# A change to a kernel

A Trainium2 kernel in raw Bass. Each change is traced through the code before it is run; then its result is given, and at the end why.

## The inputs

From the reference program:

~~~python
kernel_name = 'mk_recurrent_d1_jaxref_r4_b219f5'
_drawn_inputs = setup_inputs
def setup_inputs(seed: int=0):
    np.random.seed(seed)
    _w = jnp.asarray
    def _L0_attn_setup():
        import jax, jax.numpy as jnp
        import numpy as np
        BASE_THETA = 0.5
        K_DOP = 0.2
        K_NOR = 0.15
        K_SERO = 0.1
        DIM = 256
        key = jax.random.key(seed)
        ks = jax.random.split(key, 9)
        scale = 1.0 / np.sqrt(DIM)
        x = jax.random.normal(ks[0], (2, 512, DIM), dtype=jnp.float32)
        Wq = jax.random.normal(ks[1], (DIM, DIM), dtype=jnp.float32) * scale
        bq = jnp.zeros((DIM,), dtype=jnp.float32)
        Wk = jax.random.normal(ks[2], (DIM, DIM), dtype=jnp.float32) * scale
        bk = jnp.zeros((DIM,), dtype=jnp.float32)
        Wv = jax.random.normal(ks[3], (DIM, DIM), dtype=jnp.float32) * scale
        bv = jnp.zeros((DIM,), dtype=jnp.float32)
        Wo = jax.random.normal(ks[4], (DIM, DIM), dtype=jnp.float32) * scale
        bo = jnp.zeros((DIM,), dtype=jnp.float32)
        return {'x': x, 'Wq': Wq, 'bq': bq, 'Wk': Wk, 'bk': bk, 'Wv': Wv, 'bv': bv, 'Wo': Wo, 'bo': bo}
    _L0_attn_in = _L0_attn_setup()
    def _L0_ffn_setup():
        import jax, jax.numpy as jnp
        import numpy as np
        TOP_K = 2
        key = jax.random.key(seed)
        k1, k2, k3 = jax.random.split(key, 3)
        B, S, H, E = (4, 512, 256, 8)
        x = jax.random.normal(k1, (B, S, H), dtype=jnp.float32)
        gate_w = jax.random.normal(k2, (E, H), dtype=jnp.float32) / np.sqrt(H)
        gate_b = jnp.zeros((E,), dtype=jnp.float32)
        expert_w = jax.random.normal(k3, (E, H, H), dtype=jnp.float32) / np.sqrt(H)
        expert_b = jnp.zeros((E, H), dtype=jnp.float32)
        return {'x': x, 'gate_w': gate_w, 'gate_b': gate_b, 'expert_w': expert_w, 'expert_b': expert_b}
    _L0_ffn_in = _L0_ffn_setup()
    _d = {'L0_attn_x': _L0_attn_in['x'], 'L0_attn_Wq': _L0_attn_in['Wq'], 'L0_attn_bq': _L0_attn_in['bq'], 'L0_attn_Wk': _L0_attn_in['Wk'], 'L0_attn_bk': _L0_attn_in['bk'], 'L0_attn_Wv': _L0_attn_in['Wv'], 'L0_attn_bv': _L0_attn_in['bv'], 'L0_attn_Wo': _L0_attn_in['Wo'], 'L0_attn_bo': _L0_attn_in['bo'], 'L0_ffn_gate_w': _L0_ffn_in['gate_w'], 'L0_ffn_gate_b': _L0_ffn_in['gate_b'], 'L0_ffn_expert_w': _L0_ffn_in['expert_w'], 'L0_ffn_expert_b': _L0_ffn_in['expert_b']}
    _x0 = _d['L0_attn_x']
    _d['L0_attn_x'] = jax.random.normal(jax.random.fold_in(jax.random.key(seed), 1), (1, 4096, 256), dtype=_x0.dtype)
    del _x0
    return _d
def setup_inputs(seed=0):
    import zlib
    import numpy as np
    out = dict(_drawn_inputs(seed))
    spreads = {'L0_attn_bq': (0.0, 0.8),
     'L0_attn_bk': (0.0, 0.8),
     'L0_attn_bv': (0.0, 0.342),
     'L0_attn_bo': (0.0, 0.342),
     'L0_ffn_gate_b': (0.0, 0.8),
     'L0_ffn_expert_b': (0.0, 0.8)}
    factors = {}
    for name, (base, spread) in spreads.items():
        noise = np.random.default_rng([zlib.crc32(name.encode()), seed]).standard_normal(out[name].shape)
        drawn = base * np.exp(spread * noise) if base else spread * noise
        out[name] = jnp.asarray(drawn.astype(out[name].dtype))
    for name, factor in factors.items():
        out[name] = (out[name] * factor).astype(out[name].dtype)
    return out
~~~

## The kernel

This version passes the check below. Parts that the changes do not touch are left out, as marked.

~~~python
from contextlib import ExitStack
import concourse.bass as bass
from concourse import mybir
F32 = mybir.dt.float32
F32R = mybir.dt.float32r
I32 = mybir.dt.int32
U32 = mybir.dt.uint32
ALU = mybir.AluOpType
ACT = mybir.ActivationFunctionType
AX = mybir.AxisListType
P = 128
S = 4096
D = 256
KD = D // P
E = 8
NT = S // P
GT = 2
NG = NT // GT
GW = GT * P
BANK = 512
VG = D + E
EPS = 1e-5
RSQRT_MAGIC = float(0x5F3759DF)
BATCHES = (2, 3, 5, 6)
BEND = [sum(BATCHES[:n + 1]) for n in range(len(BATCHES))]
BT = max(BATCHES) * GT
UT = 2
UR = UT * P
NU = 2 * S // UR + E - 1
XBUF = 3
REGION = S + UR
SPARE = E - 1
XROWS = E * REGION + SPARE * UR
XPARTS = (4, 12, 16)
XEND = [sum(XPARTS[:n + 1]) for n in range(len(XPARTS))]
NB = S // GW
KPC = 4
CPB = NT // KPC
NS = NB * CPB
RING = 12
EXP_LAG = 10
SHIFT_LAG = 9
PV_LAG = 12
PBUF = 2
VW = D + 2
EARLY = 7
UNITS = (0, 0, 0, 0, 0, 20, 19)
def after(engine, semaphore, count):
    if count > 0:
        engine.wait_ge(semaphore, count)
class Steps:
    def __init__(self, engine, semaphore):
        self.engine, self.semaphore, self.n = engine, semaphore, 0
    def count(self, instruction):
        self.n += 1
        instruction.then_inc(self.semaphore, 1)
    def wait(self):
        self.engine.wait_ge(self.semaphore, self.n)
    def wait_for(self, instruction):
        self.count(instruction)
        self.wait()
def passes(hi, lo, moving_hi, moving_lo):
    return ((hi, moving_hi), (hi, moving_lo), (lo, moving_hi))
def build(nc, x, wq, wk, wv, wo_t, small, gate_0, expert_rows, expert_0, bo, out):
    xs_dram = nc.dram_tensor("expert_rows_scratch", [XROWS, D], F32).ap()
    ys_dram = nc.dram_tensor("expert_out_scratch", [NU * UR, D], F32).ap()
    xt_dram = nc.dram_tensor("xn_t_scratch", [NG, 2, P, KD, GW], F32).ap()
    x2, out2 = x[0], out[0]
    ctx = ExitStack()
    with ctx:
        def sb(name, shape, dt=F32, where=ctx, side="left"):
            return where.enter_context(nc.sbuf_tensor(name, shape, dt, side=side))
        def ps(name, shape, where):
            return where.enter_context(nc.psum_tensor(name, shape, F32))
        def sem(name):
            return ctx.enter_context(nc.semaphore(name))
        ident = sb("ident", [P, P])
        k_hi = sb("k_hi", [P, KD, S], F32R)
        k_lo = sb("k_lo", [P, KD, S], F32R)
        with ExitStack() as shared:
            wq_f = sb("wq_f", [P, KD, D], F32, shared)
            wk_f = sb("wk_f", [P, KD, D], F32, shared)
        xq = [(sb("xq_hi0", [P, KD, GW], F32R), sb("xq_lo0", [P, KD, GW], F32R))]
        slot = sb("slot", [P, NT, 2], U32)
        y_row = sb("y_row", [P, NT, 2], U32)
        weight = sb("weight", [P, NT, 2])
        k_ready, k_hi_done, k_lo_done, v_lo = map(sem, ("k_ready", "k_hi_done", "k_lo_done", "v_lo"))
        st_stored = [sem(f"st_stored{f}") for f in range(NG)]
        scattered = [sem(f"scattered{b}") for b in range(len(BATCHES))]
        ones_set, counted, weighted, slots_done = map(sem, ("ones_set", "counted", "weighted", "slots_done"))
        ffn = ExitStack()
        ew_hi = sb("ew_hi", [P, KD, E * D], F32R, ffn, "right")
        with ExitStack() as shared:
            ew = sb("ew", [P, KD, E * D], F32, shared, "right")
        ew_lo = sb("ew_lo", [P, KD, E * D], F32R, ffn, "right")
        idx = sb("idx", [P, NU], F32, ffn, "right")
        count = sb("count", [P, E], F32, ffn, "right")
        ends = sb("ends", [1, E], I32, ffn, "right")
        skip = sb("skip", [P, E], F32, ffn, "right")
        zeros = sb("zeros", [P, P], F32, ffn, "right")
        table = sb("table", [1, 2, NU], I32, ffn, "right")
        ew_low, padded = sem("ew_low"), sem("padded")
        phase12 = ExitStack()
        x_all = sb("x_all", [P, NT, D], F32, phase12, "right")
        a_hi = sb("a_hi", [P, KD, D], F32R, phase12, "right")
        a_lo = sb("a_lo", [P, KD, D], F32R, phase12, "right")
        vg_hi = sb("vg_hi", [P, KD, VG], F32R, phase12, "right")
        vg_lo = sb("vg_lo", [P, KD, VG], F32R, phase12, "right")
        ew0 = sb("ew0", [P, E * D], F32, phase12, "right")
        tri = sb("tri", [P, P], F32, phase12, "right")
        ones = sb("ones", [P, P], F32, phase12, "right")
        not0 = sb("not0", [P, 1], F32, phase12, "right")
        stats = sb("stats", [P, NT, 6], F32, phase12, "right")
        total = sb("total", [P, NT], F32, phase12, "right")
        spread = sb("spread", [P, NT], F32, phase12, "right")
        var = sb("var", [P, NT], F32, phase12, "right")
        newton = sb("newton", [P, NT], F32, phase12, "right")
        rstd = sb("rstd", [P, NT], F32, phase12, "right")
        shift = sb("shift", [P, NT], F32, phase12, "right")
        rev = sb("rev", [P, 1, E], F32, phase12, "right")
        logits = sb("logits", [P, NT, E], F32, phase12, "right")
        top1 = sb("top1", [P, BT, 1], F32, phase12, "right")
        top2 = sb("top2", [P, BT, 1], F32, phase12, "right")
        rank1 = sb("rank1", [P, BT, 1], F32, phase12, "right")
        rank2 = sb("rank2", [P, BT, 1], F32, phase12, "right")
        equal = sb("equal", [P, BT, E], F32, phase12, "right")
        rest = sb("rest", [P, BT, E], F32, phase12, "right")
# ... lines 128 to 132 left out
        before = sb("before", [P, 1, E], F32, phase12, "right")
        gexp = sb("gexp", [P, BT, E + 1], F32, phase12, "right")
        gsum = sb("gsum", [P, BT, 1], F32, phase12, "right")
        ginv = sb("ginv", [P, BT, 1], F32, phase12, "right")
        ps_x = ps("ps_x", [P, 2, KD, GW], phase12)
        ps_r = ps("ps_r", [P, BANK], phase12)
        ps_a = ps("ps_a", [P, KD, D], phase12)
        EW_PARTS = [(k, slice(h, h + E * D // 2)) for k in (1, 0) for h in (0, E * D // 2)]
# ... lines 141 to 149 left out
        def group(a, f):
            return a[:, :, f * GW:(f + 1) * GW]
        def xn_transposes(pe, f):
            pe.wait_ge(xn_ready, f + 1)
            after(pe, xt_lo, f - 1)
            for t in range(GT):
                for k in range(KD):
                    tr = nc.tensor.transpose(ps_x[:, f % 2, k, t * P:(t + 1) * P],
                                             x_all[:, f * GT + t, k * P:(k + 1) * P], ident[:])
            tr.then_inc(xt_ready, 1)
        def normalise(act, f):
            part = next(n for n, end in enumerate(XEND) if f * GT < end)
            act.wait_ge(ln_done[part], 1)
            for t in range(GT):
                tile = f * GT + t
                last = nc.scalar.activation(x_all[:, tile, 1:], x_all[:, tile, 1:], ACT.Identity,
                                            scale=rstd[:, tile:tile + 1], bias=shift[:, tile:tile + 1])
            last.then_inc(xn_ready, 1)
        def xn_high(act, f):
            act.wait_ge(xt_ready, f + 1)
            nc.scalar.copy(group(k_hi, f), ps_x[:, f % 2]).then_inc(xt_hi, 1)
        def xn_low(dve, f):
            dve.wait_ge(xt_hi, f + 1)
            nc.vector.tensor_tensor(group(k_lo, f), ps_x[:, f % 2], group(k_hi, f).bitcast(F32), ALU.subtract
                                    ).then_inc(xt_lo, 1)
        def statistics(dve, tiles):
            for tile in tiles:
                part = next(n for n, end in enumerate(XEND) if tile < end)
                dve.wait_ge(x_part[part], 16)
                nc.vector.bn_stats(stats[:, tile, :], x_all[:, tile, :]).then_inc(stats_done, 1)
        def layer_norm_terms(engine, unit, step, part, beside=None):
            tiles = slice(XEND[part] - XPARTS[part], XEND[part])
# ... lines 182 to 202 left out
        with nc.Block() as block:
            with ExitStack() as ph:
# ... lines 205 to 219 left out
                def load_x(engine, n):
                    tiles = slice(XEND[n] - XPARTS[n], XEND[n])
                    engine.dma_start(x_all[:, tiles, :], x2[tiles.start * P:tiles.stop * P, :].rearrange("(t p) d -> p t d", p=P)
                                     ).then_inc(x_part[n], 16)
                def rows(a):
                    return a.rearrange("(k p) n -> p k n", p=P)
                def less_first(unit, full, raw, col):
                    for k in range(KD):
                        unit.tensor_scalar(full[:, k, 1:], raw[:, k, 1:], raw[:, k, 0:1], None, ALU.subtract)
                    return unit.tensor_copy(full[:, :, 0:1], small_sb[:, :, E + col:E + col + 1])
                @block.sync
                def _(sp):
                    load_x(sp, 0)
                    sp.dma_start(wv_sb[:], rows(wv)).then_inc(v_in, 16)
                    sp.dma_start(wo_sb[:], rows(wo_t)).then_inc(o_in, 16)
                    load_x(sp, 1)
                    load_x(sp, 2)
                    sp.dma_start(wq_sb[:], rows(wq)).then_inc(qk_in, 16)
                    sp.dma_start(wk_sb[:], rows(wk)).then_inc(qk_in, 16)
                    sp.dma_start(ew0[:], expert_0.partition_broadcast(P)).then_inc(ew0_in, 16)
                    for k in (1, 0):
                        sp.dma_start(ew[:, k, :], expert_rows[k * P:(k + 1) * P, :]).then_inc(ew_in[k], 16)
                @block.gpsimd
                def _(pool):
                    nc.gpsimd.memset(ident[:], 0.0).then_inc(pool_const, 1)
                    nc.gpsimd.iota(idx_i[:], [[1, NU]], base=0, channel_multiplier=0).then_inc(pool_const, 1)
                    nc.gpsimd.memset(ones[:], 1.0).then_inc(pool_const, 1)
                    nc.gpsimd.memset(tri[:], 1.0).then_inc(pool_const, 1)
                    pool.wait_ge(pool_const, 4)
                    nc.gpsimd.affine_select(out=ident[:], in_=ident[:], compare_op=ALU.not_equal, fill=1.0, base=0,
                                            pattern=[[-1, P]], channel_multiplier=1).then_inc(pool_const, 1)
                    nc.gpsimd.affine_select(out=tri[:], in_=tri[:], compare_op=ALU.is_gt, fill=0.0, base=0,
                                            pattern=[[1, P]], channel_multiplier=-1).then_inc(pool_const, 1)
                    layer_norm_terms(pool, nc.gpsimd, Steps(pool, ln_steps[1]), 1)
# ... lines 254 to 268 left out
                def _(act):
                    act.dma_start(small_sb[:], small).then_inc(small_in, 16)
                    act.dma_start(gw0[:], gate_0.partition_broadcast(P)).then_inc(gate_in, 16)
                    act.dma_start(bo_sb[:], bo).then_inc(o_in, 16)
                    normalise(act, 0)
                    xn_high(act, 0)
                    normalise(act, 1)
                    act.wait_ge(v_product, 1)
                    nc.scalar.copy(vg_hi[:, :, 0:D], ps_b[:]).then_inc(v_high, 1)
                @block.vector
                def _(dve):
# ... lines 280 to 292 left out
                    def fold_values():
                        dve.wait_ge(v_in, 16)
                        dve.wait_ge(small_in, 16)
                        less_first(nc.vector, wv_f, wv_sb, 2).then_inc(v_folded, 1)
# ... lines 297 to 316 left out
            A_STEP = 11
            ENDS_STEP = NG + 3
            def load_queries(sp, j):
                after(sp, scores, CPB * (j - 1))
                for n, part in enumerate(xq[j % 2]):
                    sp.dma_start(part[:].bitcast(F32), xt_dram[j, n]).then_inc(xq_loaded[j % 2], 16)
            def ps_k(g):
                return ps_v[:, g // 2 % 2, g % 2].rearrange("p (k n) -> p k n", k=KD)
            @block.sync
            def _(sp):
                def pad(first_row):
                    sp.dma_start(xs_dram[first_row, :].rearrange("(p t) d -> p (t d)", t=UT).rearrange("p (c n) -> p c n", n=P),
                                 zeros[:].rearrange("p (o n) -> p o n", o=1).broadcast_to([P, UT * D // P, P])
                                 ).then_inc(padded, 16)
# ... lines 331 to 344 left out
            def _(pool):
                layer_norm_terms(pool, nc.gpsimd, Steps(pool, ln_steps[2]), 2)
                for b, end in enumerate(BEND):
# ... lines 348 to 358 left out
                    for tile in range((end - BATCHES[b]) * GT, end * GT):
                        for n in range(2):
                            pool.indirect_dma_start(xs_dram[:, :], bass.IndirectOffsetOnAxis(slot[:, tile, n:n + 1], 0),
                                                    x_all[:, tile, :], None).then_inc(scattered[b], 16)
            @block.tensor
            def _(pe):
# ... lines 365 to 387 left out
                def ranks(b):
                    n = BATCHES[b] * GT
                    pe.wait_ge(both_done, b + 1)
                    after(pe, cum_done, b)
                    out = ps_r[:, 0:BT * E].rearrange("p (t e) -> p t e", e=E)
                    nc.tensor.matmul(out[:, 0:n], ones[:], before[:].broadcast_to([P, n, E]), start=True, stop=False)
                    for back in range(1, n):
                        nc.tensor.matmul(out[:, 0:n], ones[:], both[:, BT - back:BT - back + n], start=False, stop=False)
                    nc.tensor.matmul(out[:, 0:n], tri[:], both[:, BT:BT + n], start=False, stop=True).then_inc(rank_ready, 1)
# ... lines 397 to 425 left out
            def _(act):
                def split_v(f):
                    act.wait_ge(vg_ready, f + 1)
                    nc.scalar.copy(vals[:, f * GT:(f + 1) * GT, 0:D], ps_v[:, f % 2, :, 0:D])
                    nc.scalar.copy(logits[:, f * GT:(f + 1) * GT, :], ps_v[:, f % 2, :, D:VG]).then_inc(v_hi, 1)
                def split_k(g):
                    act.wait_ge(k_ready, g + 1)
                    act.wait_ge(st_stored[g], 32)
                    nc.scalar.copy(group(k_hi, g), ps_k(g)).then_inc(k_hi_done, 1)
                def expert_high(n):
                    k, half = EW_PARTS[n]
                    act.wait_ge(ew_diff, n + 1)
                    nc.scalar.copy(ew_hi[:, k, half], ew[:, k, half]).then_inc(ew_high, 1)
                def gate_exp(b):
                    n = BATCHES[b] * GT
                    act.wait_ge(diff_ready, b + 1)
                    nc.scalar.activation(gexp[:, 0:n], gexp[:, 0:n], ACT.Exp).then_inc(gexp_ready, 1)
# ... lines 443 to 450 left out
                for f in range(2, 2 * NG):
# ... lines 452 to 457 left out
                    if f == A_STEP + 1:
                        act.wait_ge(a_product, 1)
                        nc.scalar.copy(a_hi[:], ps_a[:]).then_inc(a_high, 1)
                    if f < NG:
                        split_v(f)
# ... lines 463 to 469 left out
            def _(dve):
                gate = Steps(dve, gate_steps)
                def split_v(f):
                    dve.wait_ge(v_hi, f + 1)
                    nc.vector.tensor_tensor(vals[:, f * GT:(f + 1) * GT, VW:VW + D], ps_v[:, f % 2, :, 0:D],
                                            vals[:, f * GT:(f + 1) * GT, 0:D].bitcast(F32), ALU.subtract
                                            ).then_inc(v_lo, 1)
                def split_k(g):
                    dve.wait_ge(k_hi_done, g + 1)
                    nc.vector.tensor_tensor(group(k_lo, g), ps_k(g), group(k_hi, g).bitcast(F32), ALU.subtract
                                            ).then_inc(k_lo_done, 1)
                def expert_diff(n):
                    k, half = EW_PARTS[n]
                    dve.wait_ge(ew0_in, 16)
                    dve.wait_ge(ew_in[k], 16)
                    nc.vector.scalar_tensor_tensor(ew[:, k, half], ew0[:, half], not0[:] if k == 0 else -1.0, ew[:, k, half],
                                                   ALU.mult, ALU.add).then_inc(ew_diff, 1)
                def expert_low(n):
                    k, half = EW_PARTS[n]
                    dve.wait_ge(ew_high, n + 1)
                    nc.vector.tensor_tensor(ew_lo[:, k, half], ew[:, k, half], ew_hi[:, k, half].bitcast(F32),
                                            ALU.subtract).then_inc(ew_low, 1)
                def batch(b):
                    n = BATCHES[b] * GT
                    return n, slice(BEND[b] * GT - n, BEND[b] * GT)
                def pick_first(b):
                    n, tiles = batch(b)
                    dve.wait_ge(v_hi, BEND[b])
                    after(dve, diff_ready, b)
                    gate.wait_for(nc.vector.tensor_reduce(top1[:, 0:n], logits[:, tiles], AX.X, ALU.max))
# ... lines 500 to 532 left out
                def logit_diffs(b):
                    n, tiles = batch(b)
                    after(dve, weighted, b)
                    nc.vector.tensor_tensor(gexp[:, 0:n, E:], top2[:, 0:n], top1[:, 0:n], ALU.subtract)
                    nc.vector.tensor_tensor(gexp[:, 0:n, 0:E], logits[:, tiles], top1[:, 0:n].broadcast_to([P, n, E]),
                                            ALU.subtract).then_inc(diff_ready, 1)
                def gate_weights(b):
                    n, tiles = batch(b)
                    dve.wait_ge(gexp_ready, b + 1)
                    gate.wait_for(nc.vector.tensor_reduce(gsum[:, 0:n], gexp[:, 0:n, 0:E], AX.X, ALU.add))
                    gate.wait_for(nc.vector.reciprocal(ginv[:, 0:n], gsum[:, 0:n]))
                    nc.vector.tensor_scalar(weight[:, tiles, 0:1], ginv[:, 0:n], 0.5, None, ALU.mult)
                    nc.vector.scalar_tensor_tensor(weight[:, tiles, 1:2], gexp[:, 0:n, E:], 0.5, ginv[:, 0:n],
                                                   ALU.mult, ALU.mult).then_inc(weighted, 1)
# ... lines 547 to 557 left out
                for f in range(2, 2 * NG):
                    if f + 2 < NG:
                        xn_low(dve, f + 2)
                    if f in BEND[1:]:
                        pick_first(BEND.index(f))
                        pick_second(BEND.index(f))
                    if f - 1 in BEND[1:]:
                        slots(BEND.index(f - 1))
                    if f < NG:
                        split_v(f)
                    else:
                        split_k(f - NG)
                    if f - 1 in BEND[1:]:
                        logit_diffs(BEND.index(f - 1))
                    if f == A_STEP + 1:
                        dve.wait_ge(a_high, 1)
                        nc.vector.tensor_tensor(a_lo[:], ps_a[:], a_hi[:].bitcast(F32), ALU.subtract).then_inc(a_low, 1)
                    if f - 3 in BEND:
                        gate_weights(BEND.index(f - 3))
                    if f - NG - 1 in range(len(EW_PARTS)):
                        expert_diff(f - NG - 1)
                    if f - NG - 4 in range(len(EW_PARTS)):
                        expert_low(f - NG - 4)
                    if f == ENDS_STEP + 1:
                        dve.wait_ge(rank_ready, len(BATCHES) + 1)
                        nc.vector.tensor_copy(ends[:], ps_r[0:1, 0:E])
                        nc.vector.scalar_tensor_tensor(count[:], idx[:, 0:E], -float(REGION), ps_r[:, 0:E], ALU.mult, ALU.add
                                                       ).then_inc(counted, 1)
            phase12.close()
            att = ExitStack()
            th = sb("th", [P, KPC, GW], F32, att)
            zmax = sb("zmax", [P, KPC, GW], F32, att)
            ring = [sb(f"ring{n}", [P, KPC, GW], F32, att) for n in range(EARLY)]
            ps_s = ps("ps_s", [P, 2, KPC, GW], att)
            xr = sb("xr", [P, XBUF, UT, D], F32, ffn, "right")
            xt2_hi = sb("xt2_hi", [P, 2, KD, UR], F32R, ffn, "right")
            xt2_lo = sb("xt2_lo", [P, 2, KD, UR], F32R, ffn, "right")
            y_sb = sb("y_sb", [P, 2, UT, D], F32, ffn, "right")
            ffn_ps = ExitStack()
            ps_t = ps("ps_t", [P, 2, KD, UR], ffn_ps)
            ps_y = ps("ps_y", [P, 2, UT, D], ffn_ps)
            th_done, a_done, c_done, tz_done, b_done = map(sem, ("th_done", "a_done", "c_done", "tz_done", "b_done"))
            table_steps, table_ready = sem("table_steps"), sem("table_ready")
            xr_loaded = [sem(f"xr_loaded{n}") for n in range(XBUF)]
            y_stored = [sem("y_stored0"), sem("y_stored1")]
            t_ready, t_hi, t_lo, y_ready, y_out = map(sem, ("t_ready", "t_hi", "t_lo", "y_ready", "y_out"))
            TABLE_STEP = 2
            UEND = [sum(UNITS[:n + 1]) for n in range(EARLY)]
            def units(s):
                return range(UEND[s] - UNITS[s], UEND[s])
            third = ps_y[:].rearrange("p a t d -> p (a t) d")
            UNITS_FROM = next(s for s in range(EARLY) if UNITS[s])
            assert UNITS_FROM == 5
            def chunk_ps(s):
                return third if s in (1, 4) else ps_s[:, {2: 1, 3: 0}.get(s, s % 2)]
            def score(s):
                j, c = s // CPB, s % CPB
                for kt in range(KPC):
                    key = slice((c * KPC + kt) * P, (c * KPC + kt + 1) * P)
                    n = 0
                    for k in range(KD):
                        for left, right in passes(k_hi[:, k, key], k_lo[:, k, key],
                                                  xq[j % 2][0][:, k, :], xq[j % 2][1][:, k, :]):
                            mm = nc.tensor.matmul(chunk_ps(s)[:, kt, :], left, right, start=n == 0, stop=n == 3 * KD - 1)
                            n += 1
                mm.then_inc(scores, 1)
            def tanh_half(act, s):
                act.wait_ge(scores, s + 1)
                after(act, a_done, s)
                nc.scalar.activation(th[:], chunk_ps(s), ACT.Tanh, scale=0.5).then_inc(th_done, 1)
            def tanh_full(act, s):
                act.wait_ge(a_done, s + 1)
                nc.scalar.activation(chunk_ps(s), chunk_ps(s), ACT.Tanh).then_inc(tz_done, 1)
            def running_max(dve, s):
                dve.wait_ge(th_done, s + 1)
                if s % CPB == 0:
                    nc.vector.tensor_scalar(zmax[:], chunk_ps(s), 0.0, None, ALU.max).then_inc(c_done, 1)
                else:
                    dve.wait_ge(c_done, s)
                    nc.vector.scalar_tensor_tensor(zmax[:], chunk_ps(s), 0.0, zmax[:], ALU.max, ALU.max).then_inc(c_done, 1)
            def add_relu(s):
                nc.vector.scalar_tensor_tensor(ring[s % RING][:], chunk_ps(s), 0.0, th[:], ALU.max, ALU.add).then_inc(a_done, 1)
            def theta(dve, s):
                dve.wait_ge(tz_done, s + 1)
                er = ring[s % RING]
                nc.vector.scalar_tensor_tensor(er[:], chunk_ps(s), 1.5, er[:], ALU.mult, ALU.add).then_inc(b_done, 1)
            @block.sync
            def _(sp):
                def load_unit(u):
                    after(sp, t_ready, u - XBUF + 1)
                    row = sp.value_load(table[0:1, 0, u:u + 1], min_val=0, max_val=XROWS - UR)
                    sp.dma_start(xr[:, u % XBUF].rearrange("p t d -> p (t d)"),
                                 xs_dram[bass.ds(row, UR), :].rearrange("(p t) d -> p (t d)", t=UT)
                                 ).then_inc(xr_loaded[u % XBUF], 16)
                for f in range(NG):
                    sp.wait_ge(st_stored[f], 32)
# ... lines 654 to 661 left out
            def _(pe):
                def transposes(u):
                    pe.wait_ge(xr_loaded[u % XBUF], 16 * (u // XBUF + 1))
                    after(pe, t_lo, u - 1)
                    for t in range(UT):
                        for k in range(KD):
                            tr = nc.tensor.transpose(ps_t[:, u % 2, k, t * P:(t + 1) * P],
                                                     xr[:, u % XBUF, t, k * P:(k + 1) * P], ident[:])
                    tr.then_inc(t_ready, 1)
                def experts(u, col):
                    pe.wait_ge(t_lo, u + 1)
                    after(pe, y_out, u - 1)
                    for t in range(UT):
                        n = 0
                        for k in range(KD):
                            hi, lo = (a[:, u % 2, k, t * P:(t + 1) * P] for a in (xt2_hi, xt2_lo))
                            for left, right in passes(hi, lo, *(w[:, k, bass.ds(col, D)] for w in (ew_hi, ew_lo))):
                                mm = nc.tensor.matmul(ps_y[:, u % 2, t, :], left, right, start=n == 0, stop=n == 3 * KD - 1)
                                n += 1
                    mm.then_inc(y_ready, 1)
# ... lines 682 to 684 left out
                pe.wait_ge(counted, 1)
                for s in range(EARLY):
                    after(pe, b_done, {2: 0, 3: 1, 4: 2, 5: 3, 6: 4}.get(s, 0))
                    score(s)
                    for u in units(s):
                        if u == 0:
                            pe.wait_ge(table_ready, 1)
                            transposes(0)
                            pe.wait_ge(b_done, UNITS_FROM)
                        col = pe.value_load(table[0:1, 1, u:u + 1], min_val=0, max_val=(E - 1) * D)
                        if u + 1 < NU:
                            transposes(u + 1)
                        experts(u, col)
            @block.scalar
            def _(act):
                def split(u):
                    act.wait_ge(t_ready, u + 1)
                    after(act, y_ready, u - 1)
                    nc.scalar.copy(xt2_hi[:, u % 2], ps_t[:, u % 2]).then_inc(t_hi, 1)
                def evict(u):
                    act.wait_ge(y_ready, u + 1)
                    after(act, y_stored[u % 2], 16 * (u // 2))
                    nc.scalar.copy(y_sb[:, u % 2], ps_y[:, u % 2]).then_inc(y_out, 1)
                def store_unit(u):
                    act.wait_ge(y_out, u + 1)
                    act.dma_start(ys_dram[u * UR:(u + 1) * UR, :].rearrange("(p t) d -> p t d", t=UT), y_sb[:, u % 2]
                                  ).then_inc(y_stored[u % 2], 16)
                act.wait_ge(weighted, len(BATCHES))
                for s in range(EARLY):
                    if s < UNITS_FROM:
                        tanh_half(act, s)
                    if 1 <= s <= UNITS_FROM:
                        tanh_full(act, s - 1)
                    for n, u in enumerate(units(s)):
                        if u == 0:
                            split(0)
                        if u + 1 < NU:
                            split(u + 1)
                        if n == 0:
                            tanh_half(act, s)
                        if n == 2:
                            tanh_full(act, s)
                        if u > 0:
                            evict(u - 1)
                            store_unit(u - 1)
                evict(NU - 1)
                store_unit(NU - 1)
            @block.vector
            def _(dve):
                step = Steps(dve, table_steps)
                def low(u):
                    dve.wait_ge(t_hi, u + 1)
                    nc.vector.tensor_tensor(xt2_lo[:, u % 2], ps_t[:, u % 2], xt2_hi[:, u % 2].bitcast(F32), ALU.subtract
                                            ).then_inc(t_lo, 1)
                room, room2 = (ring[n][:].rearrange("p k q -> p (k q)") for n in (TABLE_STEP + 1, EARLY - 1))
                tiles, last, bound = room[:, 896:904], room[:, 904:912], room[:, 920:936]
                most = S // UR
                def across(a, n, m):
                    return a.rearrange("p (n o) -> p n o", o=1).broadcast_to([P, n, m])
                def down(a, n, m):
                    return a.rearrange("p (o m) -> p o m", o=1).broadcast_to([P, n, m])
                def unit_table():
                    passed = room[:, 0:NU * E].rearrange("p (i e) -> p i e", e=E)
                    full = room[:, 512:640].rearrange("p (e m) -> p e m", e=E)
                    upto = room[:, 640:704].rearrange("p (e f) -> p e f", e=E)
                    expert, row = room[:, 704:704 + NU], room[:, 768:768 + NU]
                    dve.wait_ge(counted, 1)
                    nc.vector.tensor_tensor(upto, across(idx[:, 0:E], E, E), down(idx[:, 0:E], E, E), ALU.is_ge)
                    step.wait_for(nc.vector.tensor_scalar(bound, idx[:, 0:most], float(UR), None, ALU.mult))
                    step.wait_for(nc.vector.tensor_tensor(full, across(count[:], E, most), down(bound, E, most), ALU.is_gt))
                    step.wait_for(nc.vector.tensor_reduce(tiles, full, AX.X, ALU.add))
                    nc.vector.tensor_scalar(skip[:], tiles, -float(UR), float(REGION), ALU.mult, ALU.add)
                    step.wait_for(nc.vector.tensor_tensor(upto, upto, down(tiles, E, E), ALU.mult))
                    step.wait_for(nc.vector.tensor_reduce(last, upto, AX.X, ALU.add))
                    step.wait_for(nc.vector.tensor_tensor(passed, across(idx[:], NU, E), down(last, NU, E), ALU.is_ge))
                    step.wait_for(nc.vector.tensor_reduce(expert, passed, AX.X, ALU.add))
                    nc.vector.tensor_scalar(expert, expert, float(E - 1), float(D), ALU.min, ALU.mult)
                    step.wait_for(nc.vector.tensor_tensor(passed, passed, down(skip[:], NU, E), ALU.mult))
                    step.wait_for(nc.vector.tensor_reduce(row, passed, AX.X, ALU.add))
                    step.wait_for(nc.vector.scalar_tensor_tensor(row, idx[:], float(UR), row, ALU.mult, ALU.add))
                    nc.vector.tensor_copy(table[:, 0, :], row[0:1])
                    nc.vector.tensor_copy(table[:, 1, :], expert[0:1]).then_inc(table_ready, 1)
                    dve.wait_ge(table_ready, 1)
                def result_rows():
                    pairs = NT * 2
                    passed = room2[:, 0:pairs * E].rearrange("p (i e) -> p i e", e=E)
                    row, skipped, region = room2[:, 512:576], room2[:, 576:640], room2[:, 640:648]
                    nc.vector.tensor_copy(row, slot[:].rearrange("p t n -> p (t n)"))
                    step.wait_for(nc.vector.tensor_scalar(region, idx[:, 0:E], float(REGION), float(REGION), ALU.mult, ALU.add))
                    step.wait_for(nc.vector.tensor_tensor(passed, across(row, pairs, E), down(region, pairs, E), ALU.is_ge))
                    step.wait_for(nc.vector.tensor_tensor(passed, passed, down(skip[:], pairs, E), ALU.mult))
                    step.wait_for(nc.vector.tensor_reduce(skipped, passed, AX.X, ALU.add))
                    step.wait_for(nc.vector.tensor_tensor(y_row[:].rearrange("p t n -> p (t n)"), row, skipped, ALU.subtract))
                def rows_gone(b):
                    dve.wait_ge(scattered[b], 16 * 2 * GT * BATCHES[b])
                for s in range(EARLY):
                    if 3 <= s:
                        rows_gone(min(s - 3, 2))
                    if s < UNITS_FROM:
                        running_max(dve, s)
                        add_relu(s)
                    if 1 <= s <= UNITS_FROM:
                        theta(dve, s - 1)
                    if s == TABLE_STEP:
                        rows_gone(0)
                        unit_table()
                    for n, u in enumerate(units(s)):
                        if u == 6:
                            rows_gone(2)
                            result_rows()
                        if u == 0:
                            low(0)
                        if u + 1 < NU:
                            low(u + 1)
                        if n == 0:
                            running_max(dve, s)
                        if n == 1:
                            add_relu(s)
                        if n == 3:
                            theta(dve, s)
            ffn_ps.close()
            ffn.close()
            with ExitStack() as ph:
                yg = sb("yg", [P, GT, 2, D], F32, ph)
                x_in3 = sb("x_in3", [P, 2, D], F32, ph)
                xq.append((sb("xq_hi1", [P, KD, GW], F32R, ph), sb("xq_lo1", [P, KD, GW], F32R, ph)))
                top_z = sb("top_z", [P, 2, 1, GW], F32, ph)
                p_hi = sb("p_hi", [P, PBUF, KPC, GW], F32R, ph)
                p_lo = sb("p_lo", [P, PBUF, KPC, GW], F32R, ph)
                zfold = sb("zfold", [P, GW], F32, ph)
                row_max = sb("row_max", [P, 2, 1], F32, ph)
                rinv = sb("rinv", [P, 2, 1], F32, ph)
                ring += [sb(f"ring{n}", [P, KPC, GW], F32, ph) for n in range(EARLY, RING)]
                ps_m = ps("ps_m", [P, 2, GW], ph)
                ps_w = ps("ps_w", [P, 2, D], ph)
                ps_o = ps("ps_o", [P, 2, BANK], ph)
                x_loaded, out_stored = [sem("x_loaded0"), sem("x_loaded1")], [sem("out_stored0"), sem("out_stored1")]
                yg_loaded = [sem("yg_loaded0"), sem("yg_loaded1")]
                folded, zt_ready, max_done, top_ready, top_done = map(sem, ("folded", "zt_ready", "max_done", "top_ready", "top_done"))
                d_done, exp_done, p_hi_done, p_lo_done, pv_done = map(sem, ("d_done", "exp_done", "p_hi_done", "p_lo_done", "pv_done"))
                d_last, p_lo_last = sem("d_last"), sem("p_lo_last")
                y1_done, mix_done, tanh_done, g_done = map(sem, ("y1_done", "mix_done", "tanh_done", "g_done"))
                rinv_done, gated, att_done = map(sem, ("rinv_done", "gated", "att_done"))
                LAST = NS - CPB
                LOW_LAST = LAST - 2
                last_o = ps_s[:, 0].rearrange("p k n -> p (k n)").rearrange("p (q n) -> p q n", q=GT)
                q_done = sem("q_done")
                def gather_step(j, q, n):
                    return CPB * j + PV_LAG + GT * q + n
                def scale_step(j, q):
                    return CPB * j + PV_LAG + 3 + q
                @block.sync
                def _(sp):
                    def load_x_rows(i):
                        par = i % 2
                        after(sp, out_stored[par], 16 * (i // 2))
                        sp.dma_start(x_in3[:, par], x2[i * P:(i + 1) * P, :]).then_inc(x_loaded[par], 16)
                    def store_out(i):
                        par = i % 2
                        sp.wait_ge(att_done, i + 1)
                        sp.dma_start(out2[i * P:(i + 1) * P, :], x_in3[:, par]).then_inc(out_stored[par], 16)
                    for par in range(2):
                        sp.wait_ge(y_stored[par], 16 * ((NU + 1 - par) // 2))
                    sp.wait_ge(y_out, NU)
                    load_queries(sp, 1)
                    sp.wait_ge(scores, EARLY + 1)
                    load_x_rows(0)
                    load_x_rows(1)
                    for j in range(NB):
                        if j + 2 < NB:
                            load_queries(sp, j + 2)
                        if j >= 1:
                            for i in (2 * j - 2, 2 * j - 1):
                                store_out(i)
                                load_x_rows(i + 2)
                    for i in (NT - 2, NT - 1):
                        store_out(i)
                    for par in range(2):
                        sp.wait_ge(out_stored[par], 16 * NT // 2)
                @block.tensor
                def _(pe):
                    def weigh(s):
                        j, c, buf = s // CPB, s % CPB, s % PBUF
# ... lines 868 to 873 left out
                        for q in range(GT):
# ... lines 875 to 877 left out
                            row = slice(q * P, (q + 1) * P)
                            for kt in range(KPC):
                                v = vals[:, c * KPC + kt, :]
                                hi, lo = p_hi[:, buf, kt, row], p_lo[:, buf, kt, row]
                                begin, end = c == 0 and kt == 0, c == CPB - 1 and kt == KPC - 1
                                nc.tensor.matmul(o[:, 0:VW], hi, v[:, 0:VW], start=begin, stop=False, skip_group_check=True)
                                nc.tensor.matmul(o[:, 0:D], hi, v[:, VW:VW + D], start=False, stop=False, skip_group_check=True)
                                mm = nc.tensor.matmul(o[:, 0:VW], lo, v[:, 0:VW], start=False, stop=end, skip_group_check=True)
                            if s == NS - 1:
                                mm.then_inc(q_done, 1)
                        if s < NS - 1:
                            mm.then_inc(pv_done, 1)
                    def maxima(j):
                        pe.wait_ge(folded, j)
                        for q in range(GT):
                            mm = nc.tensor.transpose(ps_m[:, 0, q * P:(q + 1) * P], zfold[:, q * P:(q + 1) * P], ident[:])
                        mm.then_inc(zt_ready, 1)
                    pe.wait_ge(ones_set, 1)
                    for s in range(EARLY, NS + PV_LAG):
                        j, c = s // CPB, s % CPB
                        if s < NS:
# ... lines 899 to 915 left out
                def _(act):
                    def weigh_first(j, q):
                        i = GT * j + q
                        act.wait_ge(yg_loaded[q], 32 * (j + 1))
                        after(act, g_done, i)
                        nc.scalar.activation(ps_w[:, 0], yg[:, q, 0], ACT.Identity, scale=weight[:, i, 0:1]).then_inc(y1_done, 1)
                    def shift_rows(j):
                        act.wait_ge(top_ready, j)
                        after(act, d_done, CPB * (j - 2))
                        nc.scalar.copy(top_z[:, (j - 1) % 2, 0, :], ps_m[:, 1, :]).then_inc(top_done, 1)
                    def gate_tanh(i):
                        act.wait_ge(mix_done, i + 1)
                        nc.scalar.activation(ps_w[:, 1], yg[:, i % GT, 1], ACT.Tanh).then_inc(tanh_done, 1)
                    for s in range(EARLY, NS + PV_LAG):
# ... lines 930 to 935 left out
                        if 0 <= e < NS:
# ... lines 937 to 945 left out
                            after(act, pv_done, e - PBUF + 1)
                            nc.scalar.copy(p_hi[:, e % PBUF], er[:]).then_inc(p_hi_done, 1)
                        if s < NS:
                            tanh_full(act, s)
# ... lines 950 to 955 left out
                def _(dve):
                    def mix(i):
                        dve.wait_ge(y1_done, i + 1)
                        g = yg[:, i % GT, 1]
                        nc.vector.scalar_tensor_tensor(g, g, weight[:, i, 1:2], ps_w[:, 0], ALU.mult, ALU.add).then_inc(mix_done, 1)
                    def gate(i):
                        dve.wait_ge(tanh_done, i + 1)
                        g = yg[:, i % GT, 1]
                        nc.vector.scalar_tensor_tensor(g, ps_w[:, 1], 1.0, g, ALU.add, ALU.mult).then_inc(g_done, 1)
# ... lines 965 to 987 left out
                    def shift_last(d):
                        dve.wait_ge(top_done, NB)
                        dve.wait_ge(b_done, d + 1)
                        nc.vector.tensor_tensor(ring[d % RING][:], ring[d % RING][:],
                                                top_z[:, (NB - 1) % 2].broadcast_to([P, KPC, GW]), ALU.subtract
                                                ).then_inc(d_last, 1)
                    def low_last(e):
                        dve.wait_ge(p_hi_done, e + 1)
                        dve.wait_ge(pv_done, e - PBUF + 1)
                        nc.vector.tensor_tensor(p_lo[:, e % PBUF], ring[e % RING][:], p_hi[:, e % PBUF].bitcast(F32), ALU.subtract
                                                ).then_inc(p_lo_last, 1)
                    for s in range(EARLY, NS + PV_LAG):
                        j, c = s // CPB, s % CPB
                        for q in range(GT):
                            if (s - scale_step(0, q) - 1) % CPB == 0 and s > scale_step(0, q):
                                mix(GT * ((s - scale_step(0, q) - 1) // CPB) + q)
                        if c == 0 and j <= NB:
                            dve.wait_ge(zt_ready, j)
                            nc.vector.tensor_reduce(row_max[:], ps_m[:, 0].rearrange("p (q n) -> p q n", q=GT), AX.X, ALU.max
                                                    ).then_inc(max_done, 1)
                        if LAST <= s - SHIFT_LAG < NS:
                            shift_last(s - SHIFT_LAG)
                        if LOW_LAST <= s - EXP_LAG < NS:
                            low_last(s - EXP_LAG)
                        if s < NS:
                            running_max(dve, s)
                            after(dve, p_lo_done, s - RING + 1)
                            add_relu(s)
                            if c == CPB - 1:
                                dve.wait_ge(c_done, s + 1)
                                after(dve, zt_ready, j)
                                nc.vector.tensor_reduce(zfold[:], zmax[:].rearrange("p k q -> p q k"), AX.X, ALU.max
                                                        ).then_inc(folded, 1)
                        for q in range(GT):
                            if (s - scale_step(0, q) - 1) % CPB == 0 and s > scale_step(0, q):
                                gate(GT * ((s - scale_step(0, q) - 1) // CPB) + q)
                        if s >= PV_LAG and (s - PV_LAG) % CPB == CPB - 1:
                            if s - PV_LAG < NS - 1:
                                outputs((s - PV_LAG) // CPB)
                            else:
                                last_outputs()
                        if s < NS:
                            theta(dve, s)
                @block.gpsimd
                def _(pool):
                    def gather(j, q, n):
                        i = GT * j + q
                        if j == 0:
                            for par in range(2):
                                pool.wait_ge(y_stored[par], 16 * ((NU + 1 - par) // 2))
                        after(pool, att_done, GT * (j - 1) + q + 1)
                        pool.indirect_dma_start(yg[:, q, n, :], None, ys_dram[:, :],
                                                bass.IndirectOffsetOnAxis(y_row[:, i, n:n + 1], 0)).then_inc(yg_loaded[q], 16)
                    for s in range(EARLY, NS + PV_LAG):
                        d, e = s - SHIFT_LAG, s - EXP_LAG
                        if 0 <= d < LAST:
                            pool.wait_ge(top_done, d // CPB + 1)
                            pool.wait_ge(b_done, d + 1)
                            nc.gpsimd.tensor_tensor(ring[d % RING][:], ring[d % RING][:],
                                                    top_z[:, d // CPB % 2].broadcast_to([P, KPC, GW]), ALU.subtract
                                                    ).then_inc(d_done, 1)
                        if 0 <= e < LOW_LAST:
                            pool.wait_ge(p_hi_done, e + 1)
                            after(pool, pv_done, e - PBUF + 1)
                            nc.gpsimd.tensor_tensor(p_lo[:, e % PBUF], ring[e % RING][:], p_hi[:, e % PBUF].bitcast(F32), ALU.subtract
                                                    ).then_inc(p_lo_done, 1)
                        for q in range(GT):
# ... lines 1055 to 1060 left out
def kernel(**inputs):
# ... lines 1062 to 1064 left out
    def given(name):
        return np.asarray(inputs[name])
# ... lines 1067 to 1084 left out
    for name, a in arrays.items():
        a = np.ascontiguousarray(a)
        feeds[f"in_{name}"] = a
        args.append(nc.dram_tensor(f"in_{name}", a.shape, mybir.dt.from_np(a.dtype), kind="ExternalInput").ap())
    out = nc.dram_tensor("out_y", [1, S, D], F32, kind="ExternalOutput").ap()
# ... lines 1090 to 1093 left out
~~~

## The check

Each version is built for the chip and then run in the instruction-level simulator with its race detector on. The run must end, and the outputs must be finite and agree with the reference within bounds. A version can fail by a data race, a semaphore race, a deadlock, NaN or inf, wrong values, a read of memory that it has not written, or a refusal by the build. The simulator fills memory that was never written with NaN and refuses most reads of bytes that still belong to an earlier tile.

## Change 1, to the kernel above

~~~diff
--- before.py
+++ after.py
@@ -89,6 +89,13 @@
         scattered = [sem(f"scattered{b}") for b in range(len(BATCHES))]
         ones_set, counted, weighted, slots_done = map(sem, ("ones_set", "counted", "weighted", "slots_done"))
         ffn = ExitStack()
+        with ExitStack() as shared:
+            ew0 = sb("ew0", [P, E * D], F32, shared, "right")
+        with ExitStack() as shared:
+            xr = sb("xr", [P, XBUF, UT, D], F32, shared, "right")
+            y_sb0 = sb("y_sb0", [P, UT, D], F32, shared, "right")
+        xq.append((sb("xq_hi1", [P, KD, GW], F32R, ctx, "right"), sb("xq_lo1", [P, KD, GW], F32R, ctx, "right")))
+        sb("behind_queries", [P, E * D - 2 * KD * GW], F32, ffn, "right")
         ew_hi = sb("ew_hi", [P, KD, E * D], F32R, ffn, "right")
         with ExitStack() as shared:
             ew = sb("ew", [P, KD, E * D], F32, shared, "right")
@@ -106,7 +113,6 @@
         a_lo = sb("a_lo", [P, KD, D], F32R, phase12, "right")
         vg_hi = sb("vg_hi", [P, KD, VG], F32R, phase12, "right")
         vg_lo = sb("vg_lo", [P, KD, VG], F32R, phase12, "right")
-        ew0 = sb("ew0", [P, E * D], F32, phase12, "right")
         tri = sb("tri", [P, P], F32, phase12, "right")
         ones = sb("ones", [P, P], F32, phase12, "right")
         not0 = sb("not0", [P, 1], F32, phase12, "right")
@@ -589,10 +595,9 @@
             zmax = sb("zmax", [P, KPC, GW], F32, att)
             ring = [sb(f"ring{n}", [P, KPC, GW], F32, att) for n in range(EARLY)]
             ps_s = ps("ps_s", [P, 2, KPC, GW], att)
-            xr = sb("xr", [P, XBUF, UT, D], F32, ffn, "right")
             xt2_hi = sb("xt2_hi", [P, 2, KD, UR], F32R, ffn, "right")
             xt2_lo = sb("xt2_lo", [P, 2, KD, UR], F32R, ffn, "right")
-            y_sb = sb("y_sb", [P, 2, UT, D], F32, ffn, "right")
+            y_sb = [y_sb0, sb("y_sb1", [P, UT, D], F32, ffn, "right")]
             ffn_ps = ExitStack()
             ps_t = ps("ps_t", [P, 2, KD, UR], ffn_ps)
             ps_y = ps("ps_y", [P, 2, UT, D], ffn_ps)
@@ -704,10 +709,10 @@
                 def evict(u):
                     act.wait_ge(y_ready, u + 1)
                     after(act, y_stored[u % 2], 16 * (u // 2))
-                    nc.scalar.copy(y_sb[:, u % 2], ps_y[:, u % 2]).then_inc(y_out, 1)
+                    nc.scalar.copy(y_sb[u % 2][:], ps_y[:, u % 2]).then_inc(y_out, 1)
                 def store_unit(u):
                     act.wait_ge(y_out, u + 1)
-                    act.dma_start(ys_dram[u * UR:(u + 1) * UR, :].rearrange("(p t) d -> p t d", t=UT), y_sb[:, u % 2]
+                    act.dma_start(ys_dram[u * UR:(u + 1) * UR, :].rearrange("(p t) d -> p t d", t=UT), y_sb[u % 2][:]
                                   ).then_inc(y_stored[u % 2], 16)
                 act.wait_ge(weighted, len(BATCHES))
                 for s in range(EARLY):
@@ -807,7 +812,6 @@
             with ExitStack() as ph:
                 yg = sb("yg", [P, GT, 2, D], F32, ph)
                 x_in3 = sb("x_in3", [P, 2, D], F32, ph)
-                xq.append((sb("xq_hi1", [P, KD, GW], F32R, ph), sb("xq_lo1", [P, KD, GW], F32R, ph)))
                 top_z = sb("top_z", [P, 2, 1, GW], F32, ph)
                 p_hi = sb("p_hi", [P, PBUF, KPC, GW], F32R, ph)
                 p_lo = sb("p_lo", [P, PBUF, KPC, GW], F32R, ph)
@@ -843,10 +847,11 @@
                         par = i % 2
                         sp.wait_ge(att_done, i + 1)
                         sp.dma_start(out2[i * P:(i + 1) * P, :], x_in3[:, par]).then_inc(out_stored[par], 16)
+                    sp.wait_ge(t_ready, NU)
+                    load_queries(sp, 1)
                     for par in range(2):
                         sp.wait_ge(y_stored[par], 16 * ((NU + 1 - par) // 2))
                     sp.wait_ge(y_out, NU)
-                    load_queries(sp, 1)
                     sp.wait_ge(scores, EARLY + 1)
                     load_x_rows(0)
                     load_x_rows(1)
~~~

### Trace

1. The hunks in order.
 - Hunk 1: `ew0` (8 KiB per partition) goes to the top of the right stack. Its bytes are shared with `xr` (6 KiB) plus `y_sb0` (2 KiB), then with `xq_hi1`, `xq_lo1` (2 KiB each, kept in `ctx`) plus the filler `behind_queries` (4 KiB, in `ffn`).
 - Hunk 2: `ew0` leaves `phase12`, where it stood after `vg_lo`.
 - Hunk 3: `xr` leaves the late `ffn` list; `y_sb` becomes a list of two 2 KiB tiles.
 - Hunk 4: `evict` and `store_unit` index that list.
 - Hunk 5: `xq_hi1`, `xq_lo1` leave `ph`.
 - Hunk 6: `load_queries(sp, 1)` moves before the `y_stored` and `y_out` waits and gains `sp.wait_ge(t_ready, NU)`.

2. Sizes at the top. `ew0` is 8*256*4 = 8192 B. `xr` is 3*2*256*4 = 6144 and `y_sb0` is 2048, together 8192. The two query tiles take the first 4096 B, all inside `xr`. `behind_queries` is (2048-1024)*4 = 4096. Stack order is sound: the queries are pushed before anything in `ffn`, so `ffn.close()` pops down to them.

3. Is `xr` or `y_sb0` written while `ew0` is still read? The last reader is `expert_diff(3)`. ScalarE waits `ew_diff` for it in `expert_high`, and VectorE waits `ew_high` in `expert_low` before `unit_table` signals `table_ready`. `load_unit(0)` needs `table`; its wait is in unprinted lines, but a legal value load of `table` must follow `table_ready`. `evict` is on ScalarE, which has itself waited `ew_diff`. Ordered.

4. Is `xq[1]` loaded over `xr` too early? NU = 39, and `sp.wait_ge(t_ready, NU)` follows every transpose, the only reader of `xr`. Each transpose waited for its load. The bytes of `y_sb0` are not under the queries. No fault there.

5. `y_sb[u % 2][:]` has shape [P, UT, D], the same as the old slice. `y_sb[0]` is reused after `y_stored[0]`, as before. Legal operands on ScalarE and the DMA.

6. Space. Hunks 1 and 2 move 8192 B from `phase12` to the top, so that phase's total stays. In the expert phase `xr` plus `y_sb` still total 10240 B. In the last phase the 4 KiB of queries change sides. Every peak is as before.

7. The positions do change. `x_all` was the first tile of `phase12`, directly below the `ffn` tiles. Now 8192 B more stand above it, so `x_all` and `a_hi` to `vg_lo` lie 8192 B lower; tiles after the old `ew0` stay put. The left tiles `th`, `zmax`, `ring0` to `ring6` are allocated after `phase12.close()` and can lie under `x_all`. The printed code shows no barrier between the stages: all sit in one `nc.Block()`. Ordering rests on semaphores.

8. Bytes on the left. `ident` 512, `k_hi` and `k_lo` 65536, `xq[0]` 4096, `slot`, `y_row`, `weight` 768: 70912. `vals` is written up to column 514, so 32*514*4 = 65792 more; its allocation is unprinted, but it must live to the end. That gives 136704. Then come `th` to 140800, `zmax` to 144896, `ring0` to 148992, `ring1` to 153088, `ring2` to 157184, `ring3` to 161280, `ring4` to 165376, `ring5` to 169472 and `ring6` to 173568.

9. Bytes on the right, counted from the highest possible limit, 224 KiB = 229376. The early `ffn` tiles take 32768 for `ew_hi` and `ew_lo`, plus 160+32+32+32+512+320 = 1088: 33856. Before the change `x_all` began at 229376-33856-32768 = 162752. After it, it begins at 154560. Any scratch, or any unprinted left tile, only increases the overlap with the rings. Had `vals` been on the right, the gap would be the same.

10. What guards the rings against the scatter? The scatter DMAs read `x_all[:, tile, :]` and finish on `scattered[b]`. Batches hold tiles 0..3, 4..9, 10..19 and 20..31. On VectorE the guards are `if 3 <= s: rows_gone(min(s - 3, 2))`: s = 3 waits batch 0, s = 4 batch 1, s = 5 and 6 batch 2. The wait at s = 2 is `rows_gone(0)`, placed after `add_relu(s)` and before `unit_table()`, which writes `ring3`. So the guards suppose that `x_all` begins no lower than `ring3`.

11. Running s = 2 after the change. `add_relu(2)` writes `ring[2]`, bytes 153088 to 157184. `x_all` begins at 154560 or lower, so at least 2624 B of `ring[2]` are tiles 0, 1 and part of 2. No `rows_gone` precedes that write. Its own waits are `th_done` 3, and through it `scores` and `weighted`, and `c_done` 2; none of these printed waits includes a scatter completion.

12. Could program order or another chain supply it? Slots being computed shows only that a scatter may be issued, not that its source was read. The Trainium skill's DMA page states that only the full completion semaphore shows that a transfer is done. SP must wait `scattered` before the unit loads, but units run from s = 5. Some SP lines before the first queries are unprinted; a scatter wait there would make the `rows_gone` waits pointless. The suspicion stands.

13. s = 3 fails similarly. `ring[3]` covers offsets from at least 2624 to 6720 of `x_all`, tiles 2 to 6. Only batch 0 is waited, while tiles 4 to 6 belong to batch 1. `unit_table` at s = 2 writes up to element 936 of the same ring, also over tile 5. `ring[4]` reaches offset 10816, past tile 10 of batch 2, with only batch 1 waited at s = 4.

14. Can a limit rescue it? For `ring2` to lie wholly below `x_all`, the limit must be at least 157184+74816 = 232000 B, above 224 KiB. The overlap is therefore not a matter of unseen padding.

15. Remaining places. `xt2_hi`, `xt2_lo` and `y_sb1` now cover tiles 22..31; they are written behind `t_ready`, hence behind the unit loads, which need all scatters. In the last phase `y_sb1` meets only `yg` or `x_in3`, whose writers wait `y_stored`. `ring11` ends near 219712 and `y_sb0` starts at 221184 with the highest limit; with a limit (or slack) more than 1472 B lower they would touch, and the moved query load no longer carries `y_stored` to s = 11. This one is undecided.

16. Weighing. The queries, `ew0` and operand shapes are covered. The 8 KiB shift of `x_all` under `ring2` and `ring3`, with the `rows_gone` schedule unchanged, leaves VectorE writes unordered with the scatter DMAs' reads. It is met at s = 2 at the latest, on every schedule as far as declared order goes. The forecast is a data race on SBUF.

Verdict before the run: it fails with a data race (chance of passing: 10 in 100).

### Result

The version failed with a data race.

~~~text
RaceCondition: Single-core race (core 0)
WRITE(ring1) without proper synchronization with prior op READ(x_all) that updates scattered0 to 32, but this WRITE only waited on scattered0 >= 0. The prior op is SDMA packets on SWDGE queue 0 (qPoolDynamic) engines 0,1,2,3,4,5,6,7,8,9,10,11,12,13,14,15 (#1 on engine 0).
Prior Instruction I-475 :  PL DMACopy out=[dt.float32@expert_rows_scratch_set:[[256, 36608], [1, 256]]] in=[dt.float32@x_all_set:[[8192, 128], [1, 256]], dt.uint32@slot_set+1:[[64, 128], [1, 1]], R[Pool_last_index_473]] queue=qPoolDynamic mode=Copy oob_is_err=True cce_op=AluOpType.bypass single_packet=False ant_dge_precooked=False  update:S[scattered0]+=16
Current Instruction I-4592 : DVE TensorScalarPtr out=[dt.float32@ring1_set:[[1024, 128], [1, 1024]]] in=[dt.float32@ps_y_set:[[1024, 128], [1, 1024]], 0, dt.float32@th_set:[[1024, 128], [1, 1024]]] op0=AluOpType.max reverse0=False op1=AluOpType.add reverse1=False apply_transpose=False is_tensor_scalar_addr=False is_scalar_tensor_tensor=True is_tensor_tensor_scan=False negate_second_output=False  update:S[a_done]++1
~~~

## Trying a fix

Steps 10 and 11 name this fault, one ring too late: `add_relu(1)` already writes `ring1` over tile 0, whose second scatter raises `scattered0` to 32. Each guard must come earlier, `ring6` needs batch 3, and step 15's `ring11` over `y_sb0` needs its own wait.

~~~diff
--- before.py
+++ after.py
@@ -784,6 +784,6 @@
                     dve.wait_ge(scattered[b], 16 * 2 * GT * BATCHES[b])
                 for s in range(EARLY):
-                    if 3 <= s:
-                        rows_gone(min(s - 3, 2))
+                    if 1 <= s:
+                        rows_gone(min(s - 1, 3))
                     if s < UNITS_FROM:
                         running_max(dve, s)
@@ -792,5 +792,5 @@
                         theta(dve, s - 1)
                     if s == TABLE_STEP:
-                        rows_gone(0)
+                        rows_gone(2)
                         unit_table()
                     for n, u in enumerate(units(s)):
@@ -1018,4 +1018,6 @@
                             running_max(dve, s)
                             after(dve, p_lo_done, s - RING + 1)
+                            if s == RING - 1:
+                                dve.wait_ge(y_stored[0], 16 * ((NU + 1) // 2))
                             add_relu(s)
                             if c == CPB - 1:
~~~

With `x_all` at `ring1` or above, `ring1` meets batch 0, `ring2` batch 1, `ring3` to `ring5` at most batch 2, and `ring6` batch 3; every write now waits for its batch. `y_stored[0]` ends at 320, exactly the count awaited before `ring11`. No tile moves, and the scatters likely need nothing from this stage of VectorE. A hidden overlap at a left-out line remains the risk; a pass is likely. Chance of passing: 86 in 100.

The patched version passed the check.

The run confirms the reordered guards together; the patched version was not run on a chip. They cure the race but add order: batch 3 is awaited at `s = 4`, though `ring4` reaches at most tile 15 of batch 2. "Each guard must come earlier" is too wide: `ring5` ends within batch 2, already awaited at `s = 5`. No run tested the `y_stored[0]` wait alone, so it is unproven.

## Why change 1 failed

The rule is that bytes which a DMA reads may be overwritten by a compute engine only in an order behind that DMA's completion, here shown by its full completion count. It comes from the race message and from the Trainium skill's DMA page, by which nothing less shows that a transfer is done. Before the change `x_all` began 8192 B higher, two ring tiles, so the unguarded writes of `ring1` and `ring2` lay below it.

A chip could be harmed: a late scatter would send ring data as expert rows (not run).

The trace in hindsight. The forecast was right. Steps 7 to 11 decided it. The message meets the fault one ring earlier than step 11 worked out; step 9 took the highest possible limit and step 16 said "at the latest", so neither is false. One detail of step 13 is off: offset 10816 lies inside tile 10 (10240 to 11264), not past it; that tile is still in batch 2, so the step's conclusion holds. The placement of `vals` and the unit loads' scatter waits in steps 12 and 15 rested on left-out lines. The result bears on most of step 15's doubt: by step 8's addresses, tile 0 under `ring1` puts `x_all` below 153088, over 1472 B lower than 154560, so `y_sb0` likely meets `ring11` too (not run). The early query load lost the `y_stored` order there; the patched version waits on `y_stored[0]` at `s == RING - 1`, which is the semaphore of the even units that use `y_sb0`.

To carry over. When a buffer's place in the allocation order changes, recompute which later tiles fall on every neighbour it shifts, and check that each hand-placed completion wait still precedes the first overlapping write. When a load is moved ahead of waits, list the later writes that relied on them.
